# Raw Bass kernel for the two-layer block: gathered 32×32 channel mix with residual, then a LoRA SiLU MLP with residual, in split float32r matmuls over four token groups with hand-written semaphores

A Trainium2 kernel in raw Bass, reviewed for correctness before it was run.

## The reference

~~~python
import numpy as np
import jax
import jax.numpy as jnp
def _softmax(x, axis=-1):
    return jax.nn.softmax(x, axis=axis)
def _gelu(x):
    return jax.nn.gelu(x, approximate=True)
def _silu(x):
    return jax.nn.silu(x)
def _sigmoid(x):
    return jax.nn.sigmoid(x)
def _layernorm(x, axis=-1, eps=1e-05):
    m = jnp.mean(x, axis=axis, keepdims=True)
    v = jnp.var(x, axis=axis, keepdims=True)
    return (x - m) / jnp.sqrt(v + eps)
def _scatter_add(tgt, idx, src, axis=0):
    return tgt.at[idx].add(src)
def _segment_sum(src, seg, n):
    return jax.ops.segment_sum(src, seg, n)
kernel_name = 'mk_cond_resid_d2_seqx_r8_fa2a04'
def setup_inputs(seed: int=0):
    np.random.seed(seed)
    _w = jnp.asarray
    def _rec_inputs():
        import jax
        import jax.numpy as jnp
        _rk = jax.random.key(seed)
        x = -7.109e-05 + 0.9999 * jax.random.normal(jax.random.fold_in(_rk, 1), (64, 32, 256), jnp.float32)
        _lenS = 32 - jax.random.randint(jax.random.fold_in(_rk, 7), (64,), 0, max(1, 32 // 4) + 1, jnp.int32)
        _lenS2 = 32 - jax.random.randint(jax.random.fold_in(_rk, 8), (64,), 0, max(1, 32 // 4) + 1, jnp.int32)
        itok_B_1_198 = jax.random.randint(jax.random.fold_in(_rk, 11), (64,), 1, 199, jnp.int32)
        itok_B_0_7 = jax.random.randint(jax.random.fold_in(_rk, 12), (64,), 0, 8, jnp.int32)
        return (x, itok_B_1_198, itok_B_0_7)
    x, itok_B_1_198, itok_B_0_7 = _rec_inputs()
    def _L0_cond_setup():
        import jax, jax.numpy as jnp
        import numpy as np
        B, C, T = (128, 32, 256)
        S, D = (200, 32)
        key = jax.random.key(seed)
        k1, k2, k3 = jax.random.split(key, 3)
        x = jax.random.normal(k1, (B, C, T), dtype=jnp.float32)
        conditions = jax.random.randint(k2, (B,), 0, S, dtype=jnp.int64)
        weights = jax.random.normal(k3, (S, C, D), dtype=jnp.float32) / jnp.sqrt(jnp.float32(C))
        return {'x': x, 'conditions': conditions, 'weights': weights}
    _L0_cond_all = _L0_cond_setup()
    _L0_cond_in = {k: v for k, v in _L0_cond_all.items() if k in ('weights',)}
    del _L0_cond_all
    def _L1_cond_setup():
        import jax, jax.numpy as jnp
        import numpy as np
        def _lora_linear(x, W, A, B, adapter_indices):
            base = jnp.einsum('bsd,df->bsf', x, W)
            Ai = A[adapter_indices]
            Bi = B[adapter_indices]
            lora = jnp.einsum('bsr,brf->bsf', jnp.einsum('bsd,bdr->bsr', x, Ai), Bi)
            return base + lora
        key = jax.random.key(seed)
        ks = jax.random.split(key, 10)
        H, I, N, R = (256, 1024, 8, 16)
        B, S = (4, 256)
        std_h = 1.0 / np.sqrt(H)
        std_i = 1.0 / np.sqrt(I)
        x = jax.random.normal(ks[0], (B, S, H), dtype=jnp.float32)
        adapter_indices = jax.random.randint(ks[1], (B,), 0, N, dtype=jnp.int32)
        Wg = jax.random.normal(ks[2], (H, I), dtype=jnp.float32) * std_h
        Wu = jax.random.normal(ks[3], (H, I), dtype=jnp.float32) * std_h
        Wd = jax.random.normal(ks[4], (I, H), dtype=jnp.float32) * std_i
        Ag = jax.random.normal(ks[5], (N, H, R), dtype=jnp.float32) * std_h
        Bg = jnp.zeros((N, R, I), dtype=jnp.float32) + 0.01
        Au = jax.random.normal(ks[6], (N, H, R), dtype=jnp.float32) * std_h
        Bu = jnp.zeros((N, R, I), dtype=jnp.float32) + 0.01
        Ad = jax.random.normal(ks[7], (N, I, R), dtype=jnp.float32) * std_i
        Bd = jnp.zeros((N, R, H), dtype=jnp.float32) + 0.01
        return {'x': x, 'Wg': Wg, 'Wu': Wu, 'Wd': Wd, 'Ag': Ag, 'Bg': Bg, 'Au': Au, 'Bu': Bu, 'Ad': Ad, 'Bd': Bd, 'adapter_indices': adapter_indices}
    _L1_cond_all = _L1_cond_setup()
    _L1_cond_in = {k: v for k, v in _L1_cond_all.items() if k in ('Wg', 'Wu', 'Wd', 'Ag', 'Bg', 'Au', 'Bu', 'Ad', 'Bd')}
    del _L1_cond_all
    return {'x': x, 'itok_B_1_198': itok_B_1_198, 'itok_B_0_7': itok_B_0_7, 'L0_cond_weights': _L0_cond_in['weights'], 'L1_cond_Wg': _L1_cond_in['Wg'], 'L1_cond_Wu': _L1_cond_in['Wu'], 'L1_cond_Wd': _L1_cond_in['Wd'], 'L1_cond_Ag': _L1_cond_in['Ag'], 'L1_cond_Bg': _L1_cond_in['Bg'], 'L1_cond_Au': _L1_cond_in['Au'], 'L1_cond_Bu': _L1_cond_in['Bu'], 'L1_cond_Ad': _L1_cond_in['Ad'], 'L1_cond_Bd': _L1_cond_in['Bd']}
def reference(x, itok_B_1_198, itok_B_0_7, L0_cond_weights, L1_cond_Wg, L1_cond_Wu, L1_cond_Wd, L1_cond_Ag, L1_cond_Bg, L1_cond_Au, L1_cond_Bu, L1_cond_Ad, L1_cond_Bd):
    import jax
    import jax.numpy as jnp
    def _L0_cond_ref(x, conditions, weights):
        import jax, jax.numpy as jnp
        import numpy as np
        B, C, T = (128, 32, 256)
        S, D = (200, 32)
        w = weights[conditions]
        return jnp.einsum('bct,bcd->bdt', x, w)
    def _L1_cond_ref(x, Wg, Wu, Wd, Ag, Bg, Au, Bu, Ad, Bd, adapter_indices):
        import jax, jax.numpy as jnp
        import numpy as np
        def _lora_linear(x, W, A, B, adapter_indices):
            base = jnp.einsum('bsd,df->bsf', x, W)
            Ai = A[adapter_indices]
            Bi = B[adapter_indices]
            lora = jnp.einsum('bsr,brf->bsf', jnp.einsum('bsd,bdr->bsr', x, Ai), Bi)
            return base + lora
        gate = _lora_linear(x, Wg, Ag, Bg, adapter_indices)
        up = _lora_linear(x, Wu, Au, Bu, adapter_indices)
        h = jax.nn.silu(gate) * up
        return _lora_linear(h, Wd, Ad, Bd, adapter_indices)
    x = x + _L0_cond_ref(x, itok_B_1_198, L0_cond_weights)
    x = x + _L1_cond_ref(x, L1_cond_Wg, L1_cond_Wu, L1_cond_Wd, L1_cond_Ag, L1_cond_Bg, L1_cond_Au, L1_cond_Bu, L1_cond_Ad, L1_cond_Bd, itok_B_0_7)
    return x
_drawn_inputs = setup_inputs
def setup_inputs(seed=0):
    import zlib
    import numpy as np
    out = dict(_drawn_inputs(seed))
    spreads = {'L1_cond_Bg': (0.009999999776482582, 0.2),
     'L1_cond_Bu': (0.009999999776482582, 0.2),
     'L1_cond_Bd': (0.009999999776482582, 0.2)}
    factors = {}
    for name, (base, spread) in spreads.items():
        noise = np.random.default_rng([zlib.crc32(name.encode()), seed]).standard_normal(out[name].shape)
        drawn = base * np.exp(spread * noise) if base else spread * noise
        out[name] = jnp.asarray(drawn.astype(out[name].dtype))
    for name, factor in factors.items():
        out[name] = (out[name] * factor).astype(out[name].dtype)
    return out
~~~

## The kernel

A first version; none has passed the check yet.

The kernel computes both residual layers in one pass over four groups of 512 tokens. It gathers each batch's condition matrix by row, adds the identity and multiplies by a block-diagonal tile, which gives the transposed activations directly. All eight adapters' A matrices are packed into one 128-row product and a mask keeps each batch's own adapter, so the LoRA terms accumulate into the same PSUM banks as the base matmuls. Each operand is split into a high and a low float32r part and multiplied in three passes for near-fp32 accuracy, and all five engines are pipelined with explicit semaphores.

~~~python
from contextlib import ExitStack
import concourse.bass as bass
from concourse import mybir
from concourse.alu_op_type import AluOpType as ALU
F32 = mybir.dt.float32
F32R = mybir.dt.float32r
I32 = mybir.dt.int32
U32 = mybir.dt.uint32
ACT = mybir.ActivationFunctionType
HI, LO = 0, 1
PASSES = ((HI, HI), (HI, LO), (LO, HI))
def cond_lora_block(
    nc: bass.Bass,
    x: bass.AP,
    condition: bass.AP,
    adapter: bass.AP,
    w_cond: bass.AP,
    Wg: bass.AP,
    Wu: bass.AP,
    Wd: bass.AP,
    Ag: bass.AP,
    Bg: bass.AP,
    Au: bass.AP,
    Bu: bass.AP,
    Ad: bass.AP,
    Bd: bass.AP,
    out: bass.AP,
):
    B, C, H = x.shape
    S = w_cond.shape[0]
    I = Wg.shape[1]
    N, _, R = Ag.shape
    P = 128
    TB = P // C
    TILES = B * C // P
    GT = 4
    T = GT * P
    GROUPS = TILES // GT
    GB = GT * TB
    HK = H // P
    Q = I // P
    WCH = 4
    WC = I // WCH
    QC = Q // WCH
    NR = N * R
    assert NR == P and T == 512 and TB * C == P and H == 256
    AC = 2 * HK + Q
    A_ROWS = N * AC
    RB = R // 4
    tiles_of = lambda ap: ap.rearrange("b c t -> (b c) t").rearrange("(j p) t -> p j t", p=P)
    x_dram = tiles_of(x)
    out_dram = tiles_of(out)
    w_rows = w_cond.rearrange("s c d -> (s c) d")
    with ExitStack() as ctx:
        def sb(name, shape, dt):
            return ctx.enter_context(nc.sbuf_tensor(name, shape, dt))
        def sem(name):
            return ctx.enter_context(nc.semaphore(name))
        ident = sb("ident", [P, P], F32)
        ident_r = sb("ident_r", [P, P], F32R)
        eye_c = sb("eye_c", [P, C], F32)
        p_index = sb("p_index", [P, 1], F32)
        c_index = sb("c_index", [P, 1], F32)
        cond_bc = sb("cond_bc", [P, B], I32)
        adapter_bc = sb("adapter_bc", [P, B], I32)
        w_row_index = sb("w_row_index", [P, TILES], U32)
        mask_d = sb("mask_d", [P, B], F32)
        mask_ge = sb("mask_ge", [P, B], F32)
        mask = sb("mask", [P, B], F32)
        x_raw = sb("x_raw", [P, GT, H], F32)
        xs = [sb(f"x_{s}", [P, GT, H], F32R) for s in ("hi", "lo")]
        w_gathered = sb("w_gathered", [P, TILES, C], F32)
        w_plus_i = sb("w_plus_i", [P, GT, C], F32)
        mix = [sb(f"mix_{s}", [P, GT, P], F32R) for s in ("hi", "lo")]
        x1 = [sb(f"x1_{s}", [P, HK, T], F32R) for s in ("hi", "lo")]
        w_raw = [sb(f"w_raw_{m}", [P, HK, I], F32) for m in ("g", "u")]
        w_gu = [[sb(f"w_{m}_{s}", [P, HK, I], F32R) for s in ("hi", "lo")] for m in ("g", "u")]
        wd = [sb(f"wd_{s}", [P, Q, H], F32R) for s in ("hi", "lo")]
        a_rows = sb("a_rows", [A_ROWS, P, R], F32)
        a_t = [sb(f"a_t_{s}", [P, AC, N, R], F32R) for s in ("hi", "lo")]
        b_raw = sb("b_raw", [P, 2 * I + H], F32)
        b_all = [sb(f"b_{s}", [P, 2 * I + H], F32R) for s in ("hi", "lo")]
        z32 = sb("z32", [P, T], F32)
        z = [[sb(f"z_{m}_{s}", [P, T], F32R) for s in ("hi", "lo")] for m in ("g", "u")]
        zd = [sb(f"zd_{s}", [P, T], F32R) for s in ("hi", "lo")]
        h32 = sb("h32", [P, 2, T], F32)
        h = [sb(f"h_{s}", [P, Q, T], F32R) for s in ("hi", "lo")]
        out_sb = sb("out_sb", [P, GT, H], F32)
        bank = [ctx.enter_context(nc.psum_tensor(f"bank{i}", [P, 512], F32)) for i in range(8)]
        ps_gate, ps_up, ps_out, ps_misc = bank[0:2], bank[2:4], bank[4:6], bank[6:8]
        wd_raw = w_raw[0][:, :, :].rearrange("p k n -> p (k n)").rearrange("p (q n) -> p q n", q=Q)
        cond_in = sem("cond_in")
        adapter_in = sem("adapter_in")
        x_in = sem("x_in")
        a_in = sem("a_in")
        w_in = [sem(f"w_in{c}") for c in range(WCH)]
        b_in = sem("b_in")
        wd_in = sem("wd_in")
        gathered = [sem(f"gathered{g}") for g in range(GROUPS)]
        consts_ready = sem("consts_ready")
        index_const_ready = sem("index_const_ready")
        ident_memset = sem("ident_memset")
        index_ready = sem("index_ready")
        eye_ready = sem("eye_ready")
        mix_zeroed = sem("mix_zeroed")
        mask_step = sem("mask_step")
        mask_ready = sem("mask_ready")
        ident_r_ready = sem("ident_r_ready")
        x_hi_ready = sem("x_hi_ready")
        x_lo_ready = sem("x_lo_ready")
        w_plus_i_ready = sem("w_plus_i_ready")
        mix_hi_ready = sem("mix_hi_ready")
        mix_ready = sem("mix_ready")
        a_turned = sem("a_turned")
        a_hi_ready = sem("a_hi_ready")
        a_ready = sem("a_ready")
        w_hi_ready = sem("w_hi_ready")
        w_ready = sem("w_ready")
        b_hi_ready = sem("b_hi_ready")
        b_ready = sem("b_ready")
        wd_hi_ready = sem("wd_hi_ready")
        wd_ready = sem("wd_ready")
        mixed = sem("mixed")
        x1_hi_ready = sem("x1_hi_ready")
        x1_ready = sem("x1_ready")
        z_done = sem("z_done")
        z_masked = sem("z_masked")
        z_hi_ready = sem("z_hi_ready")
        z_ready = sem("z_ready")
        gate_up_done = sem("gate_up_done")
        silu_done = sem("silu_done")
        h_done = sem("h_done")
        h_hi_ready = sem("h_hi_ready")
        h_ready = sem("h_ready")
        residual_done = sem("residual_done")
        zd_done = sem("zd_done")
        zd_masked = sem("zd_masked")
        zd_hi_ready = sem("zd_hi_ready")
        zd_ready = sem("zd_ready")
        out_done = sem("out_done")
        out_copied = sem("out_copied")
        out_stored = [sem(f"out_stored{b}") for b in range(2)]
        block = ctx.enter_context(nc.Block())
        def group_mask(g):
            return mask[:, bass.ds(g * GB, GB)].unsqueeze(2).to_broadcast([P, GB, C])
        def by_batch(ap):
            return ap.rearrange("p (b c) -> p b c", c=C)
        def a_source(b, first, n_chunks):
            v = bank[b][:, :].rearrange("p (r e) -> p r e", r=4)
            return v[:, :, first:first + N * n_chunks].rearrange("p r (n c) -> p n c r", n=N)
        def a_place(s, b, first, n_chunks):
            v = a_t[s][:, first:first + n_chunks, :, 4 * b:4 * b + 4]
            return v.rearrange("p c n r -> p n c r")
        A_PARTS = [(0, 0, HK), (N * HK, HK, HK), (2 * N * HK, 2 * HK, Q)]
        @block.sync
        def _(sp):
            sp.dma_start(cond_bc[:, :], condition.partition_broadcast(P)).then_inc(cond_in, 16)
            sp.dma_start(x_raw[:, :, :], x_dram[:, 0:GT, :]).then_inc(x_in, 16)
            for (row, _, k), A in zip(A_PARTS, (Ag, Au, Ad)):
                sp.dma_start(a_rows[row:row + N * k, :, :],
                             A.rearrange("n t r -> (n t) r").rearrange("(e p) r -> e p r", p=P)
                             ).then_inc(a_in, 16)
            for c in range(WCH):
                for m, W in enumerate((Wg, Wu)):
                    sp.dma_start(w_raw[m][:, :, c * WC:(c + 1) * WC],
                                 W.rearrange("(k p) n -> p k n", p=P)[:, :, c * WC:(c + 1) * WC]
                                 ).then_inc(w_in[c], 16)
            sp.wait_ge(w_ready, 2 * WCH)
            sp.dma_start(wd_raw, Wd.rearrange("(q p) n -> p q n", p=P)).then_inc(wd_in, 16)
            def store(g):
                for b in range(2):
                    sp.wait_ge(out_copied, 2 * g + b + 1)
                    sp.dma_start(out_dram[:, bass.ds(g * GT + 2 * b, 2), :],
                                 out_sb[:, 2 * b:2 * b + 2, :]).then_inc(out_stored[b], 16)
            with sp.Fori(0, GROUPS - 1) as g:
                sp.wait_ge(x_hi_ready, g + 1)
                sp.wait_ge(x_lo_ready, g + 1)
                sp.dma_start(x_raw[:, :, :], x_dram[:, bass.ds(g * GT + GT, GT), :]).then_inc(x_in, 16)
                store(g)
            store(GROUPS - 1)
            for b in range(2):
                sp.wait_ge(out_stored[b], 16 * GROUPS)
        @block.gpsimd
        def _(pool):
            nc.gpsimd.iota(p_index[:, :], [[0, 1]], base=0, channel_multiplier=1,
                           allow_small_or_imprecise_dtypes=True).then_inc(index_const_ready, 1)
            for q in range(TB):
                nc.gpsimd.iota(c_index[q * C:(q + 1) * C, :], [[0, 1]], base=0, channel_multiplier=1,
                               allow_small_or_imprecise_dtypes=True).then_inc(index_const_ready, 1)
            nc.gpsimd.memset(ident[:, :], 0.0).then_inc(ident_memset, 1)
            pool.wait_ge(ident_memset, 1)
            nc.gpsimd.affine_select(out=ident[:, :], in_=ident[:, :], compare_op=ALU.not_equal, fill=1.0,
                                    base=0, pattern=[[-1, P]], channel_multiplier=1
                                    ).then_inc(consts_ready, 1)
            pool.wait_ge(index_ready, TB)
            for j in range(TILES):
                nc.gpsimd.indirect_dma_start(
                    w_gathered[:, j, :], None, w_rows,
                    bass.IndirectOffsetOnAxis(ap=w_row_index[:, j:j + 1], axis=0),
                ).then_inc(gathered[j // GT], 16)
                if j == GT - 1:
                    pool.wait_ge(x_hi_ready, 1)
                    nc.gpsimd.tensor_tensor(xs[LO][:, :, :], x_raw[:, :, :], xs[HI][:, :, :].bitcast(F32),
                                            ALU.subtract).then_inc(x_lo_ready, 1)
            def z_lo(g):
                for m in range(2):
                    pool.wait_ge(z_hi_ready, 2 * g + m + 1)
                    nc.gpsimd.tensor_tensor(z[m][LO][:, :], z32[:, :], z[m][HI][:, :].bitcast(F32),
                                            ALU.subtract).then_inc(z_ready, 1)
            for m in range(2):
                pool.wait_ge(b_hi_ready, m + 1)
                nc.gpsimd.tensor_tensor(b_all[LO][:, m * I:(m + 1) * I], b_raw[:, m * I:(m + 1) * I],
                                        b_all[HI][:, m * I:(m + 1) * I].bitcast(F32),
                                        ALU.subtract).then_inc(b_ready, 1)
            z_lo(0)
            pool.wait_ge(b_hi_ready, 3)
            nc.gpsimd.tensor_tensor(b_all[LO][:, 2 * I:], b_raw[:, 2 * I:],
                                    b_all[HI][:, 2 * I:].bitcast(F32), ALU.subtract).then_inc(b_ready, 1)
            def group(g, more):
                for i in range(Q):
                    pool.wait_ge(h_hi_ready, Q * g + i + 1)
                    nc.gpsimd.tensor_tensor(h[LO][:, i, :], h32[:, i % 2, :], h[HI][:, i, :].bitcast(F32),
                                            ALU.subtract).then_inc(h_ready, 1)
                    if more and i == 4:
                        pool.wait_ge(x_hi_ready, g + 2)
                        nc.gpsimd.tensor_tensor(xs[LO][:, :, :], x_raw[:, :, :],
                                                xs[HI][:, :, :].bitcast(F32),
                                                ALU.subtract).then_inc(x_lo_ready, 1)
                pool.wait_ge(zd_hi_ready, g + 1)
                nc.gpsimd.tensor_tensor(zd[LO][:, :], z32[:, :], zd[HI][:, :].bitcast(F32),
                                        ALU.subtract).then_inc(zd_ready, 1)
                if more:
                    z_lo(g + 1)
            with pool.Fori(0, GROUPS - 1) as g:
                group(g, True)
            group(GROUPS - 1, False)
        @block.scalar
        def _(act):
            act.dma_start(adapter_bc[:, :], adapter.partition_broadcast(P)).then_inc(adapter_in, 16)
            for m, Bm in enumerate((Bg, Bu, Bd)):
                act.dma_start(b_raw[:, m * I:m * I + Bm.shape[2]],
                              Bm.rearrange("n r i -> (n r) i")).then_inc(b_in, 16)
            def x_hi(g):
                act.wait_ge(x_in, 16 * g + 16)
                nc.scalar.copy(xs[HI][:, :, :], x_raw[:, :, :]).then_inc(x_hi_ready, 1)
            def x1_hi(g):
                for k in range(HK):
                    act.wait_ge(mixed, HK * g + k + 1)
                    nc.scalar.copy(x1[HI][:, k, :], ps_misc[k][:, :]).then_inc(x1_hi_ready, 1)
            def z_hi(g):
                for m in range(2):
                    act.wait_ge(z_masked, 2 * g + m + 1)
                    nc.scalar.copy(z[m][HI][:, :], z32[:, :]).then_inc(z_hi_ready, 1)
            def w_hi(c):
                act.wait_ge(w_in[c], 32)
                for m in range(2):
                    nc.scalar.copy(w_gu[m][HI][:, :, c * WC:(c + 1) * WC],
                                   w_raw[m][:, :, c * WC:(c + 1) * WC]).then_inc(w_hi_ready, 1)
            x_hi(0)
            for b in range(RB):
                act.wait_ge(a_turned, b + 1)
                for row, chunk, k in A_PARTS:
                    nc.scalar.copy(a_place(HI, b, chunk, k), a_source(b, row, k)).then_inc(a_hi_ready, 1)
            x1_hi(0)
            w_hi(0)
            act.wait_ge(b_in, 48)
            for m in range(2):
                nc.scalar.copy(b_all[HI][:, m * I:(m + 1) * I],
                               b_raw[:, m * I:(m + 1) * I]).then_inc(b_hi_ready, 1)
            z_hi(0)
            for c in range(1, WCH):
                w_hi(c)
            nc.scalar.copy(b_all[HI][:, 2 * I:], b_raw[:, 2 * I:]).then_inc(b_hi_ready, 1)
            act.wait_ge(wd_in, 16)
            nc.scalar.copy(wd[HI][:, :, :], wd_raw).then_inc(wd_hi_ready, 1)
            def group(g, more):
                for i in range(Q):
                    act.wait_ge(gate_up_done, Q * g + i + 1)
                    if i >= 2:
                        act.wait_ge(h_ready, Q * g + i - 1)
                    nc.scalar.activation(h32[:, i % 2, :], ps_gate[i % 2][:, :], ACT.Silu
                                         ).then_inc(silu_done, 1)
                    if more and i == 3:
                        x_hi(g + 1)
                    act.wait_ge(h_done, Q * g + i + 1)
                    nc.scalar.copy(h[HI][:, i, :], h32[:, i % 2, :]).then_inc(h_hi_ready, 1)
                if more:
                    x1_hi(g + 1)
                act.wait_ge(zd_masked, g + 1)
                nc.scalar.copy(zd[HI][:, :], z32[:, :]).then_inc(zd_hi_ready, 1)
                if more:
                    z_hi(g + 1)
            with act.Fori(0, GROUPS - 1) as g:
                group(g, True)
            group(GROUPS - 1, False)
        @block.vector
        def _(dve):
            for s in (HI, LO):
                nc.vector.memset(mix[s][:, :, :].bitcast(F32), 0.0).then_inc(mix_zeroed, 1)
            dve.wait_ge(index_const_ready, 1 + TB)
            dve.wait_ge(cond_in, 16)
            for q in range(TB):
                at = slice(q * C, (q + 1) * C)
                nc.vector.tensor_scalar(w_row_index[at, :], cond_bc[at, q::TB], float(C), c_index[at, :],
                                        ALU.mult, ALU.add).then_inc(index_ready, 1)
            dve.wait_ge(consts_ready, 1)
            for q in range(TB):
                at = slice(q * C, (q + 1) * C)
                nc.vector.tensor_copy(eye_c[at, :], ident[at, at]).then_inc(eye_ready, 1)
            nc.vector.tensor_copy(ident_r[:, :], ident[:, :]).then_inc(ident_r_ready, 1)
            dve.wait_ge(adapter_in, 16)
            nc.vector.tensor_scalar(mask_d[:, :], adapter_bc[:, :], -float(R), p_index[:, :],
                                    ALU.mult, ALU.add).then_inc(mask_step, 1)
            dve.wait_ge(mask_step, 1)
            nc.vector.tensor_scalar(mask_ge[:, :], mask_d[:, :], 0.0, None, ALU.is_ge).then_inc(mask_step, 1)
            dve.wait_ge(mask_step, 2)
            nc.vector.scalar_tensor_tensor(mask[:, :], mask_d[:, :], R - 0.5, mask_ge[:, :],
                                           ALU.is_lt, ALU.mult).then_inc(mask_ready, 1)
            def mix_parts(g):
                nc.vector.tensor_tensor(w_plus_i[:, :, :], w_gathered[:, bass.ds(g * GT, GT), :],
                                        eye_c[:, :].unsqueeze(1).to_broadcast([P, GT, C]),
                                        ALU.add).then_inc(w_plus_i_ready, 1)
                dve.wait_ge(w_plus_i_ready, g + 1)
                for q in range(TB):
                    at = slice(q * C, (q + 1) * C)
                    nc.vector.tensor_copy(mix[HI][at, :, at], w_plus_i[at, :, :]).then_inc(mix_hi_ready, 1)
                dve.wait_ge(mix_hi_ready, TB * g + TB)
                for q in range(TB):
                    at = slice(q * C, (q + 1) * C)
                    nc.vector.tensor_tensor(mix[LO][at, :, at], w_plus_i[at, :, :],
                                            mix[HI][at, :, at].bitcast(F32),
                                            ALU.subtract).then_inc(mix_ready, 1)
            def x1_lo(g):
                for k in range(HK):
                    dve.wait_ge(x1_hi_ready, HK * g + k + 1)
                    nc.vector.tensor_tensor(x1[LO][:, k, :], ps_misc[k][:, :], x1[HI][:, k, :].bitcast(F32),
                                            ALU.subtract).then_inc(x1_ready, 1)
            def z_mask(g, first):
                for m in range(2):
                    dve.wait_ge(z_done, 2 * g + m + 1)
                    if m == 1:
                        dve.wait_ge(z_ready, 2 * g + 1)
                    elif not first:
                        dve.wait_ge(zd_ready, g)
                    nc.vector.tensor_tensor(by_batch(z32[:, :]), by_batch(ps_misc[m][:, :]), group_mask(g),
                                            ALU.mult).then_inc(z_masked, 1)
            def w_lo(c):
                for m in range(2):
                    dve.wait_ge(w_hi_ready, 2 * c + m + 1)
                    nc.vector.tensor_tensor(w_gu[m][LO][:, :, c * WC:(c + 1) * WC],
                                            w_raw[m][:, :, c * WC:(c + 1) * WC],
                                            w_gu[m][HI][:, :, c * WC:(c + 1) * WC].bitcast(F32),
                                            ALU.subtract).then_inc(w_ready, 1)
            dve.wait_ge(mix_zeroed, 2)
            dve.wait_ge(eye_ready, TB)
            dve.wait_ge(gathered[0], 16 * GT)
            mix_parts(0)
            for b in range(RB):
                for n, (row, chunk, k) in enumerate(A_PARTS):
                    dve.wait_ge(a_hi_ready, len(A_PARTS) * b + n + 1)
                    nc.vector.tensor_tensor(a_place(LO, b, chunk, k), a_source(b, row, k),
                                            a_place(HI, b, chunk, k).bitcast(F32),
                                            ALU.subtract).then_inc(a_ready, 1)
            x1_lo(0)
            w_lo(0)
            dve.wait_ge(mask_ready, 1)
            z_mask(0, True)
            for c in range(1, WCH):
                w_lo(c)
            dve.wait_ge(wd_hi_ready, 1)
            nc.vector.tensor_tensor(wd[LO][:, :, :], wd_raw, wd[HI][:, :, :].bitcast(F32),
                                    ALU.subtract).then_inc(wd_ready, 1)
            for g in range(1, GROUPS):
                dve.wait_ge(gathered[g], 16 * GT)
            def group(g, more):
                for i in range(Q):
                    dve.wait_ge(silu_done, Q * g + i + 1)
                    nc.vector.tensor_tensor(h32[:, i % 2, :], h32[:, i % 2, :], ps_up[i % 2][:, :],
                                            ALU.mult).then_inc(h_done, 1)
                    if more and i == 2:
                        dve.wait_ge(mixed, HK * g + HK)
                        mix_parts(g + 1)
                if more:
                    x1_lo(g + 1)
                dve.wait_ge(zd_done, g + 1)
                nc.vector.tensor_tensor(by_batch(z32[:, :]), by_batch(ps_gate[0][:, :]), group_mask(g),
                                        ALU.mult).then_inc(zd_masked, 1)
                if more:
                    z_mask(g + 1, False)
                for b in range(2):
                    dve.wait_ge(out_done, 2 * g + b + 1)
                    dve.wait_ge(out_stored[b], 16 * g)
                    nc.vector.tensor_copy(out_sb[:, 2 * b:2 * b + 2, :].rearrange("p j t -> p (j t)"),
                                          ps_out[b][:, :]).then_inc(out_copied, 1)
            with dve.Fori(0, GROUPS - 1) as g:
                group(g, True)
            group(GROUPS - 1, False)
        @block.tensor
        def _(pe):
            pe.wait_ge(consts_ready, 1)
            pe.wait_ge(a_in, 48)
            for r in range(R):
                at = slice((r % 4) * P, (r % 4) * P + A_ROWS)
                last = nc.tensor.transpose(bank[r // 4][:, at], a_rows[:, :, r], ident[0:A_ROWS, 0:A_ROWS])
                if r % 4 == 3:
                    last.then_inc(a_turned, 1)
            def mm(o, lhsT, rhs, start, stop):
                return nc.tensor.matmul(o, lhsT, rhs, start=start, stop=stop, skip_group_check=True)
            def x1_half(g, k):
                for j in range(GT):
                    for n, (a, b) in enumerate(PASSES):
                        last = mm(ps_misc[k][:, j * P:(j + 1) * P], xs[a][:, j, k * P:(k + 1) * P],
                                  mix[b][:, j, :], j == 0 and n == 0, j == GT - 1 and n == 2)
                last.then_inc(mixed, 1)
            def mix_group(g):
                pe.wait_ge(x_lo_ready, g + 1)
                pe.wait_ge(mix_ready, TB * g + TB)
                for k in range(HK):
                    x1_half(g, k)
            def z_gate_up(g):
                pe.wait_ge(x1_ready, HK * g + HK)
                for m in range(2):
                    for k in range(HK):
                        for n, (a, b) in enumerate(PASSES):
                            last = mm(ps_misc[m][:, :],
                                      a_t[a][:, m * HK + k, :, :].rearrange("p n r -> p (n r)"),
                                      x1[b][:, k, :], k == 0 and n == 0, k == HK - 1 and n == 2)
                    last.then_inc(z_done, 1)
            mix_group(0)
            pe.wait_ge(a_ready, len(A_PARTS) * RB)
            z_gate_up(0)
            def gate_up(g, i):
                if i >= 2:
                    pe.wait_ge(h_done, Q * g + i - 1)
                pe.wait_ge(w_ready, 2 * (i // QC) + 2)
                at = slice(i * P, (i + 1) * P)
                for m, ps in enumerate((ps_gate, ps_up)):
                    for k in range(HK):
                        for n, (a, b) in enumerate(PASSES):
                            mm(ps[i % 2][:, :], w_gu[m][a][:, k, at], x1[b][:, k, :],
                               k == 0 and n == 0, False)
                    if i == 0:
                        pe.wait_ge(z_ready, 2 * g + m + 1)
                        pe.wait_ge(b_ready, m + 1)
                    bt = slice(m * I + i * P, m * I + (i + 1) * P)
                    for n, (a, b) in enumerate(PASSES):
                        last = mm(ps[i % 2][:, :], b_all[a][:, bt], z[m][b][:, :], False, n == 2)
                last.then_inc(gate_up_done, 1)
            def group(g, more):
                for i in range(Q):
                    gate_up(g, i)
                pe.wait_ge(ident_r_ready, 1)
                pe.wait_ge(out_copied, 2 * g)
                for j in range(GT):
                    for k in range(HK):
                        at = slice((j % 2) * H + k * P, (j % 2) * H + (k + 1) * P)
                        for s in (HI, LO):
                            last = mm(ps_out[j // 2][:, at], x1[s][:, k, j * P:(j + 1) * P], ident_r[:, :],
                                      j % 2 == 0 and k == 0 and s == HI, False)
                if more:
                    mix_group(g + 1)
                pe.wait_ge(h_done, Q * g + Q - 1)
                for i in range(Q):
                    pe.wait_ge(h_ready, Q * g + i + 1)
                    for n, (a, b) in enumerate(PASSES):
                        last = mm(ps_gate[0][:, :],
                                  a_t[a][:, 2 * HK + i, :, :].rearrange("p n r -> p (n r)"),
                                  h[b][:, i, :], i == 0 and n == 0, i == Q - 1 and n == 2)
                last.then_inc(zd_done, 1)
                if more:
                    z_gate_up(g + 1)
                pe.wait_ge(wd_ready, 1)
                for j in range(GT):
                    o = ps_out[j // 2][:, (j % 2) * H:(j % 2 + 1) * H]
                    tok = slice(j * P, (j + 1) * P)
                    for i in range(Q):
                        for a, b in PASSES:
                            mm(o, h[a][:, i, tok], wd[b][:, i, :], False, False)
                    if j == 0:
                        pe.wait_ge(zd_ready, g + 1)
                        pe.wait_ge(b_ready, 3)
                    for n, (a, b) in enumerate(PASSES):
                        last = mm(o, zd[a][:, tok], b_all[b][:, 2 * I:], False, j % 2 == 1 and n == 2)
                    if j % 2 == 1:
                        last.then_inc(out_done, 1)
            with pe.Fori(0, GROUPS - 1) as g:
                group(g, True)
            group(GROUPS - 1, False)
_INS = ["x", "itok_B_1_198", "itok_B_0_7", "L0_cond_weights", "L1_cond_Wg", "L1_cond_Wu", "L1_cond_Wd",
        "L1_cond_Ag", "L1_cond_Bg", "L1_cond_Au", "L1_cond_Bu", "L1_cond_Ad", "L1_cond_Bd"]
def kernel(**inputs):
    import numpy as _np
    import concourse.bacc as _bacc
    from concourse import mybir as _mybir
    from concourse.bass_utils import run_bass_kernel_spmd as _run
    nc = _bacc.Bacc("TRN2", target_bir_lowering=False, num_devices=1)
    arrays, args = {}, []
    for name in _INS:
        a = _np.ascontiguousarray(inputs[name])
        arrays[f"in_{name}_dram"] = a
        args.append(nc.dram_tensor(f"in_{name}_dram", a.shape, _mybir.dt.from_np(a.dtype),
                                   kind="ExternalInput").ap())
    out = nc.dram_tensor("out_dram", inputs["x"].shape, _mybir.dt.float32, kind="ExternalOutput").ap()
    cond_lora_block(nc, *args, out)
    r = _run(nc, [arrays], core_ids=[0])
    return r.results[0]["out_dram"]
~~~

## The check

The check is the build for the chip, then a run in the instruction-level simulator with its race detector on. The run must end, and the outputs must be finite and agree with the reference within bounds. The ways it can end:

A. it passes
B. a data race: two accesses to the same memory (SBUF, PSUM or DRAM) that nothing orders, a PSUM bank conflict among them
C. a semaphore race: a wait that different increments can meet, or an increment or clear that is not ordered with a wait and can change what the wait sees
D. deadlock or hang: instructions wait on each other for ever, whether the build finds the cycle, the simulator stops, or the run times out
E. NaN or inf turns up in an output or on the way
F. wrong values: finite, but they differ from the reference by more than the check allows
G. a read of memory that was never written or still holds another tile's data, or an access out of bounds
H. the build refuses the kernel: no space, an operand or instruction that the hardware rules do not allow, or a check of the builder such as low-precision accumulation
I. the chip stops the program with an error

## The review, before the run

**Space.** With the given shapes GROUPS=4, GT=4, HK=2, Q=8, A_ROWS=96 and RB=4. SBUF comes to about 194 KiB per partition, under the roughly 208 KiB usable. The eight 2 KiB PSUM tensors fill PSUM exactly.

**Layouts.** These agree with the reference.
- The gather index is `cond*32 + c`, with batch 4j+q taken from `cond_bc[at, q::TB]`. This assumes `iota` counts channels from the slice start.
- `a_rows` row n·k+chunk matches the `(n c)` split in `a_source`.
- The z partition is n·16+r, matching `"n r i -> (n r) i"` and the mask window [16a, 16a+15.5).
- The transposes write 96 of each 128 columns, and only those are read.

**PSUM flags.** In `x1_half` and in the residual into `ps_out`, only the first matmul of a bank starts. Later column blocks find clear bits and overwrite, then accumulate. This is sound.

**Buffer reuse, closed by waits.**
- `z32`: `z_ready >= 2g+1` guards m=1 and `zd_ready >= g` guards the next group. The zd write follows PE's wait on `z_ready` through `zd_done`.
- `h32[i%2]`: ACT waits `h_ready >= Qg+i-1`. For i<2, `gate_up_done` carries the previous group's `h_ready`.
- `ps_gate`/`ps_up`: PE waits `h_done >= Qg+i-1`, and `zd_ready` frees `ps_gate[0]`.
- `ps_misc`: the mix and z uses alternate behind `x1_ready` and `z_ready`.
- `x_raw`: SP waits for both `x_hi_ready` and `x_lo_ready`.
- `wd_raw` aliases `w_raw[0]`, and its load waits `w_ready >= 8`, after the last reader.
- `mix`: `mixed >= 2g+2` precedes the rewrite.
- `out_sb`: `out_stored[b] >= 16*g` precedes the rewrite.

**Semaphores.** Each has one incrementing engine, or a set of DMAs awaited only at the full total (48, 32, 64). The `x_in` and `out_stored[b]` transfers are serialized. No wait can be met by the wrong DMA.

**Deadlock.** Startup resolves in order: gather, mix, x1, z, remaining weights, then wd. In the steady loop, the x load, `x_hi` at i=3, `x_lo` at i=4 and `mix_group(g+1)` form no cycle. PE issues zd before `z_gate_up(g+1)`, matching DVE's order.

**Numerics.** Three split passes are ample. Zeroing `mix` through a float32 bitcast is exact; whether the build accepts that producer for a float32r operand is a small risk.

**Least trusted place: the A-matrix evacuation.** ACT runs this after one wait per bank:

`for row, chunk, k in A_PARTS: nc.scalar.copy(a_place(HI, b, chunk, k), a_source(b, row, k)).then_inc(a_hi_ready, 1)`

DVE waits `a_hi_ready >= 3*b + n + 1` and then reads `a_source(b, row, k)` for part n. For b=0, n=0 DVE proceeds at count 1. ACT has nothing holding back its copies of parts 1 and 2 from the same bank 0, across all 128 partitions.

Two engines therefore read one PSUM bank in the same quadrants with no order between them. This recurs for parts 0 and 1 of all four banks. The column ranges of different parts are disjoint, and both accesses are reads, so an ordinary byte-level race test would not object.

The Trainium skill's "PSUM — Partial Sum Buffer" page says that ScalarE-read against VectorE-read on one bank and quadrant collides, even at disjoint columns, and returns wrong data. Waiting for `3*b + 3` before DVE starts bank b would remove it.

Everywhere else the two engines use different banks. In x1, ACT moves to `ps_misc[1]` while DVE reads `ps_misc[0]`. In the gated product, ACT reads `ps_gate` and DVE reads `ps_up`.

The remaining doubt is whether the detector counts two reads as a bank conflict. If it counts only pairs with a write, the rest of the schedule looks clean.

Chances: A 38%, B 44%, C 2%, D 3%, E 1%, F 3%, G 1%, H 7%, I 1%.

Forecast: B.

## The result

The version failed with a data race.

~~~text
RaceCondition: Serialization hazard (Pool instruction with Q7 core 2 writing SBUF partitions 32-47 then Pool instruction with Q7 core 0 writing SBUF partitions 32-47): the earlier instruction is Pool instruction #6 and engine Pool is only synchronized with Pool instructions through #4 when the current instruction issues; two Q7 cores both reading, or both writing, the same 16 SBUF partitions at the same time can corrupt data and hang the Pool engine (seen on trn2 hardware). Make the Pool engine wait for the earlier instruction's completion before it issues the current one.
Earlier instruction:
I-115 :  PL Iota out=[dt.float32@p_index_set:[[1, 128], [1, 1]]] pattern=[[0, 1]] base=0 channel_multiplier=1  update:S[index_const_ready]++1
Current instruction:
I-117 :  PL Iota out=[dt.float32@c_index_set+32:[[1, 32], [1, 1]]] pattern=[[0, 1]] base=0 channel_multiplier=1  update:S[index_const_ready]++1
~~~

## The repair

A later version passed the same check. Against the failing version:

~~~diff
--- before.py
+++ after.py
@@ -185,8 +185,10 @@
             nc.gpsimd.iota(p_index[:, :], [[0, 1]], base=0, channel_multiplier=1,
                            allow_small_or_imprecise_dtypes=True).then_inc(index_const_ready, 1)
             for q in range(TB):
+                pool.wait_ge(index_const_ready, q + 1)
                 nc.gpsimd.iota(c_index[q * C:(q + 1) * C, :], [[0, 1]], base=0, channel_multiplier=1,
                                allow_small_or_imprecise_dtypes=True).then_inc(index_const_ready, 1)
+            pool.wait_ge(index_const_ready, 1 + TB)
             nc.gpsimd.memset(ident[:, :], 0.0).then_inc(ident_memset, 1)
             pool.wait_ge(ident_memset, 1)
             nc.gpsimd.affine_select(out=ident[:, :], in_=ident[:, :], compare_op=ALU.not_equal, fill=1.0,
@@ -356,8 +358,8 @@
             dve.wait_ge(gathered[0], 16 * GT)
             mix_parts(0)
             for b in range(RB):
-                for n, (row, chunk, k) in enumerate(A_PARTS):
-                    dve.wait_ge(a_hi_ready, len(A_PARTS) * b + n + 1)
+                dve.wait_ge(a_hi_ready, len(A_PARTS) * (b + 1))
+                for row, chunk, k in A_PARTS:
                     nc.vector.tensor_tensor(a_place(LO, b, chunk, k), a_source(b, row, k),
                                             a_place(HI, b, chunk, k).bitcast(F32),
                                             ALU.subtract).then_inc(a_ready, 1)
~~~

## Which parts matter

Each of these was run through the same check:

- only the part of the repair at lines 188 to 190 (from `nc.gpsimd.iota(c_index[q * C:(q + 1) * C, :], [[0, 1]], base=0, channe`) of the failing version: failed with a data race ("PsumBankConflict: PSUM bank conflict (core 0): DVE READ(bank0) and the earlier Activation READ(bank0) both use PSUM bank 0, partitions 0-31, and nothing orders them: the earlier instruction is Activation instruction #8 and engine DVE is only synchronized with Activation instructions through #6. Two engines may not access one 2048-byte PSUM bank within the same 32-partition quadrant at the same time, reads included and whether or not their bytes overlap (here partitions 0-127 on Activation and 0-127 on DVE): the bank is one single-ported RAM per partition")
- only the part of the repair at lines 359 to 360 (from `for n, (row, chunk, k) in enumerate(A_PARTS):`) of the failing version: failed with a data race, as before

## Why

**The fault that stopped the run.** The Pool stream opens with `p_index`, an `iota` over all 128 partitions. Four more `iota` instructions follow, each over one slice, `c_index[q * C:(q + 1) * C, :]`. After them comes a 128-partition `memset` of `ident`. The first Pool wait on a Pool result, `pool.wait_ge(ident_memset, 1)`, comes only after that memset, so no wait orders the five `iota` instructions among themselves.

The printed operands identify the pair. I-115 writes `p_index` on 128 partitions. I-117 writes `c_index+32` on 32 partitions, which is trip q=1, since q·C = 32. The two tensors differ and no bytes overlap.

The conflict is over who writes the partitions. The tool has Q7 core 2 writing partitions 32-47 for I-115 and core 0 writing the same partitions for I-117. By this message the 32-partition instruction is served from core 0, counted from its own first partition; that its next 16 partitions go to core 1 is inferred. Two cores may write the same 16 partitions at once, because Pool is synchronized only through its instruction #4 and `p_index` is #6. The Trainium skill's "GPSIMD Engine Reference" says consecutive Pool instructions do not form a barrier between cores; it also describes `iota` as running on each core's native 16 partitions, so the mapping for an offset slice rests on the tool message.

By the same mapping, q=0 on partitions 0-31 would use the same cores as `p_index`. That fits the tool naming q=1 first, but it is inferred.

**The second fault.** On DVE, `dve.wait_ge(a_hi_ready, len(A_PARTS) * b + n + 1)` releases part n of bank b as soon as ACT has copied that one part. ACT's remaining copies from the same bank are then unordered with DVE's read. With only the Pool part of the repair, the run reached `PsumBankConflict` on bank 0, both sides reading.

**The repair.** The runs of parts show that both hunks are needed. The Pool hunk alone fails on the PSUM conflict. The DVE hunk alone fails as before.

- `pool.wait_ge(index_const_ready, q + 1)` makes each `iota` wait for all earlier ones. With one outstanding at a time, the count can only mean the first q+1 have finished.
- `pool.wait_ge(index_const_ready, 1 + TB)` does the same before the memset. By the mapping above, core 0 would write 32-47, 64-79 and 96-111 for the slices, while the memset uses other cores there.
- `dve.wait_ge(a_hi_ready, len(A_PARTS) * (b + 1))` holds DVE off bank b until all three ACT copies are done. ACT may then run ahead only into later banks, so the two read different banks.

Both hunks are cures: each adds completion order that was missing. No changed line is unrelated.

**Not settled.** The two Pool waits were not run separately. Whether the wait at q=0, or those between disjoint slices, are needed is not run. How much the conflicting instructions would overlap in time is not shown.

## On a chip

It can go wrong wherever the accesses overlap in time. For the Pool pair this rests on the tool message, which says two cores on the same 16 partitions can corrupt data and hang the Pool engine, seen on trn2 hardware. For the PSUM pair it rests on the Trainium skill's "PSUM — Partial Sum Buffer" page, which measured ScalarE and VectorE reads of one bank and quadrant raising a collision error, mostly with wrong data returned.

## The review in hindsight

The letter was right, but the first failure was not the one named. The A-matrix evacuation that the review trusted least is a real second fault. The partial run confirms it, and the remedy the review gave, waiting for `3*b + 3`, is the repair's line. Its doubt whether two reads count is answered by the message: "reads included".

The step that went wrong is "If it counts only pairs with a write, the rest of the schedule looks clean." Pool was never checked against Pool. The review met the `iota` slices only as a layout question, "This assumes `iota` counts channels from the slice start", and its list of buffers asks which engine orders with which other engine.

The code showed the gap: a 128-partition Pool write, then Pool writes starting at partitions 0, 32, 64 and 96, then another 128-partition write, with no `pool.wait_ge` in between. The author's wait between `memset` and `affine_select` is a hint that Pool can need waits on itself. Which core serves an offset slice is less plain from the code. The missing order was visible, but the exact core assignment came from the tool.

## What to carry to other kernels

Check GpSimd against itself as well as against other engines. When Pool instructions with no wait between them start at different partitions, even with another instruction in between, different Q7 cores may serve the same 16 partitions, so put a completion wait between them even if they write different tensors. When two engines evacuate the same quadrants of one PSUM bank, release the second only after the first has finished with the whole bank; disjoint columns and read-only access do not make it safe. One reported race may hide another, so finish the audit after finding the first.
